# A change to a kernel

A Trainium2 kernel in Tile for eight cores. Each change is traced through the code before it is run; then its result is given, and at the end why.

## The reference

~~~python
import numpy as np
import jax
import jax.numpy as jnp
def _softmax(x, axis=-1):
    return jax.nn.softmax(x, axis=axis)
def _gelu(x):
    return jax.nn.gelu(x, approximate=True)
def _silu(x):
    return jax.nn.silu(x)
def _sigmoid(x):
    return jax.nn.sigmoid(x)
def _layernorm(x, axis=-1, eps=1e-05):
    m = jnp.mean(x, axis=axis, keepdims=True)
    v = jnp.var(x, axis=axis, keepdims=True)
    return (x - m) / jnp.sqrt(v + eps)
def _scatter_add(tgt, idx, src, axis=0):
    return tgt.at[idx].add(src)
def _segment_sum(src, seg, n):
    return jax.ops.segment_sum(src, seg, n)
kernel_name = 'mk_adj_preln_d1_adj_r2_5f6166'
def setup_float32(seed: int=0):
    np.random.seed(seed)
    _w = jnp.asarray
    def _rec_inputs():
        import jax
        import jax.numpy as jnp
        _gk = jax.random.key(0)
        x = 7.22e-05 + 1 * jax.random.normal(jax.random.fold_in(_gk, 1), (64, 128, 1024), jnp.float32)
        _a = jax.random.bernoulli(jax.random.fold_in(_gk, 2), 0.03125, (128, 128))
        _a = jnp.logical_or(_a, jnp.swapaxes(_a, -1, -2))
        _a = jnp.logical_or(_a, jnp.eye(128, dtype=bool))
        _af = _a.astype(jnp.float32)
        _af = _af * jax.random.uniform(jax.random.fold_in(_gk, 3), (128, 128), jnp.float32, 0.05, 0.27663)
        adj = _af
        return (x, adj)
    x, adj = _rec_inputs()
    def _L0_gnn_setup():
        import jax, jax.numpy as jnp
        import numpy as np
        N, B, T = (1024, 16, 128)
        key = jax.random.key(0)
        k1, k2, k3, k4 = jax.random.split(key, 4)
        x = jax.random.normal(k1, (B, T, N), dtype=jnp.float32)
        weight = jax.random.normal(k2, (T, T), dtype=jnp.float32) * (1.0 / np.sqrt(T))
        bias = jax.random.normal(k3, (T,), dtype=jnp.float32) * 0.01
        u = jax.random.uniform(k4, (N * N, 2), dtype=jnp.float32, minval=1e-06, maxval=1.0 - 1e-06)
        gumbel = -jnp.log(-jnp.log(u))
        return {'x': x, 'weight': weight, 'bias': bias, 'gumbel': gumbel}
    _L0_gnn_all = _L0_gnn_setup()
    _L0_gnn_in = {k: v for k, v in _L0_gnn_all.items() if k in ('bias', 'gumbel')}
    del _L0_gnn_all
    return {'x': x, 'adj': adj, 'L0_gnn_bias': _L0_gnn_in['bias'], 'L0_gnn_gumbel': _L0_gnn_in['gumbel']}
def reference_float32(x, adj, L0_gnn_bias, L0_gnn_gumbel):
    import jax
    import jax.numpy as jnp
    def _L0_gnn_ref(x, weight, bias, gumbel):
        import jax, jax.numpy as jnp
        import numpy as np
        N, B, T = (1024, 16, 128)
        xp = jnp.transpose(x, (2, 0, 1))
        n = xp.shape[0]
        xs = jax.lax.stop_gradient(xp)
        x_avg = xs.mean(axis=1)
        x_norm = x_avg / jnp.maximum(jnp.linalg.norm(x_avg, axis=-1, keepdims=True), 1e-12)
        sim = (x_norm @ x_norm.T + 1.0) * 0.5
        sim_flat = sim.reshape(-1)
        score0 = sim_flat + gumbel[:, 0]
        score1 = 1.0 - sim_flat + gumbel[:, 1]
        adj = (score0 > score1).astype(xp.dtype).reshape(n, n)
        adj_sym = jnp.clip(adj + adj.T, 0.0, 1.0)
        nmask = jnp.clip(adj_sym + jnp.eye(n, dtype=xp.dtype), 0.0, 1.0)
        common = nmask @ nmask.T
        max_common = common.max()
        valid = adj_sym * (common > 1.0).astype(xp.dtype) > 0
        struct = jnp.where(valid, common / max_common * common, 0.0)
        W = adj * struct
        deg = W.sum(axis=0)
        dinv = jnp.where(deg > 0, deg ** (-0.5), 0.0)
        Wn = dinv[:, None] * W * dinv[None, :]
        xw = jnp.einsum('nbt,to->nbo', xp, weight)
        out = jnp.einsum('sd,sbt->dbt', Wn, xw) + bias
        return jnp.transpose(out, (1, 2, 0))
    h = jnp.maximum(_layernorm(x, axis=-1), 0.0)
    x = x + _L0_gnn_ref(h, adj, L0_gnn_bias, L0_gnn_gumbel)
    return x
_drawn_inputs = setup_float32
def setup_float32(seed=0):
    import zlib
    import numpy as np
    out = dict(_drawn_inputs(seed))
    spreads = {}
    factors = {'L0_gnn_bias': 6.683, 'L0_gnn_gumbel': 5.902}
    for name, (base, spread) in spreads.items():
        noise = np.random.default_rng([zlib.crc32(name.encode()), seed]).standard_normal(out[name].shape)
        drawn = base * np.exp(spread * noise) if base else spread * noise
        out[name] = jnp.asarray(drawn.astype(out[name].dtype))
    for name, factor in factors.items():
        out[name] = (out[name] * factor).astype(out[name].dtype)
    return out
def setup_inputs():
    return {k: jnp.asarray(v).astype(jnp.bfloat16) for k, v in setup_float32(0).items()}
def reference(**inputs):
    out = reference_float32(**{k: v.astype(jnp.float32) for k, v in inputs.items()})
    return jax.tree.map(lambda v: v.astype(jnp.bfloat16), out)
~~~

## The kernel

This version passes the check below.

~~~python
from concourse import mybir
import concourse.bass as bass
from concourse.libnrt import PhysicalAddress, logical_to_physical_core_id, get_dma_mask_from_physical
G = [list(range(8))]
BF = mybir.dt.bfloat16
F32 = mybir.dt.float32
U8 = mybir.dt.uint8
ALU = mybir.AluOpType
ACT = mybir.ActivationFunctionType
NB = 8
def input_shard_spec():
    return {"x": (("core_a", "core_b", "hbm"), None, None)}
def peers(arm):
    rank = arm.logical % 8
    base = arm.logical - rank
    out = []
    for r in range(8):
        pa = PhysicalAddress.from_phys(logical_to_physical_core_id(base + r))
        out.append((pa.pnc, pa.rid, get_dma_mask_from_physical(arm.pa.phys, pa.phys)))
    return rank, out
def kernel(tc, ins, outs):
    nc = tc.nc
    x, wt, bias, gum = ins["x"], ins["adj"], ins["L0_gnn_bias"], ins["L0_gnn_gumbel"]
    out = outs[0]
    Pool = mybir.EngineType.Pool
    SP = mybir.EngineType.SP
    V, S, T, P = nc.vector, nc.scalar, nc.tensor, nc.gpsimd
    with tc.sbuf_pool(name="sbuf", bufs=1) as pool, tc.psum_pool(name="ps", bufs=7) as pp:
        def bank():
            return pp.tile([128, 512], F32, name="bank")
        def tl(shape, dt, name):
            return pool.tile(shape, dt, name=name)
        xs = tl([128, NB, 1024], BF, "xs")
        u = tl([128, NB, 1024], BF, "u")
        xw = tl([128, 8, NB, 128], BF, "xw")
        recv = tl([128, 7, NB, 1024], BF, "recv")
        slot = lambda i, a, b: recv[:, i, a:b, :].rearrange("p a b -> p (a b)")
        gc = slot(0, 2, 4).rearrange("p (k q j c) -> p k q j c", k=8, q=4, c=2)
        gr = slot(0, 4, 6)
        gp = slot(0, 6, 8).rearrange("p (c k d) -> p c k d", c=2, k=8)
        junk, junk2 = slot(1, 2, 3), slot(1, 4, 5)
        dg = slot(1, 3, 4).rearrange("p (b t) -> p b t", b=NB)
        nm8 = [slot(5, 2 + c, 3 + c).bitcast(U8).rearrange("p (r k d) -> p r k d", r=8, k=2) for c in range(4)]
        nmb = [slot(6, 2 + k, 3 + k) for k in range(6)] + [slot(4, 2 + k, 3 + k) for k in range(2)]
        rv = recv[:].rearrange("p r b n -> p r (b n)").rearrange("p r (q b n) -> p r q b n", q=4, b=NB)
        a2a = tl([128, 8, 128], BF, "a2a")
        hs = tl([128, 8, 128], BF, "hs")
        xnt = tl([128, 128], BF, "xnt")
        xno = tl([128, 128], BF, "xno")
        xna = tl([128, 8, 128], BF, "xna")
        nmo = tl([128, 8, 128], BF, "nmo")
        nmo8 = tl([128, 8, 128], U8, "nmo8")
        adjo = tl([128, 8, 128], BF, "adjo")
        ngd = tl([128, 8, 128], F32, "ngd")
        ngs = tl([128, 8, 128], F32, "ngs")
        cm = ngd
        qt = ngd[:].rearrange("p k d -> p (k d)").rearrange("p (a b) -> p a b", a=2)
        wo = tl([128, 8, 128], BF, "wo")
        wsd = tl([128, 4, 8, 32], BF, "wsd")
        wa = [tl([128, 8, 8, 32], BF, f"wa{q}") for q in range(4)]
        drow = tl([128, 128], F32, "drow")
        q0row = tl([128, 8, 32], F32, "q0row")
        dcol1 = tl([128, 1], F32, "dcol1")
        dcol = tl([128, 8, 1], F32, "dcol")
        idb = tl([128, 128], BF, "idb")
        idn = tl([128, 128], BF, "idn")
        idf = tl([128, 128], F32, "idf")
        onesb = tl([128, 1], BF, "onesb")
        onesf = tl([128, 128], F32, "onesf")
        ebig = tl([128, 128], BF, "ebig")
        wsb = tl([128, 128], BF, "wsb")
        wb = tl([128, NB, 128], BF, "wb")
        bsb = tl([128, 1], F32, "bsb")
        bsbb = tl([128, 1], BF, "bsbb")
        st = tl([128, NB, 2, 6], F32, "st")
        mv = tl([128, NB, 2], F32, "mv")
        rstd = tl([128, NB], F32, "rstd")
        asum = tl([128, NB], F32, "asum")
        nmean = tl([128, NB], F32, "nmean")
        epst = tl([128, 1], F32, "epst")
        sq = tl([128, 128], F32, "sq")
        rn = tl([128, 1], F32, "rn")
        dmask = tl([128, 1], F32, "dmask")
        dtmp = tl([128, 128], F32, "dtmp")
        fl = lambda t, a, b: t[:, a:b, :].rearrange("p k d -> p (k d)")
        pid = nc.sync.partition_id()
        pidp = P.partition_id()
        xv = x.rearrange("b t n -> t b n")
        gcp = gum.rearrange("(q k j z m) c -> q j k z (m c)", q=4, k=8, j=32, z=4)
        gvr = gum.rearrange("(i j) c -> i (j c)", j=1024)
        pa = [(0, 0, 1), (0, 1, 2), (0, 2, 4), (0, 4, 6), (0, 6, 8)]
        pb = [(q, h, h + 4) for q in range(1, 4) for h in (0, 4)]
        res = u[:].rearrange("p b n -> p (b n)").rearrange("p (q b n) -> p q b n", q=4, b=NB)
        q0b = q0row[:].rearrange("p r j -> p (r j)").unsqueeze(1)
        ov = out.rearrange("(r b) t n -> t r b n", r=8)
        def view(t, q, a, b):
            return t[:, q, a:b, :]
        def exchange(cc, base, pieces, barrier):
            n = len(pieces)
            for arm in tc.SwitchCoreId([Pool], n=128):
                rank, ps = peers(arm)
                p = ps[0]
                if rank != 0:
                    for i, pc in enumerate(pieces):
                        cc.remote_dma(view(rv[:, rank - 1], *pc), view(res, *pc), remote_sem=cc.sems[base + (rank - 1) * n + i], pid=p[0], routing_id=p[1], dma_engine_mask=p[2])
                else:
                    if barrier:
                        cc.wait_entry_barrier(synchronizes=[rv[:, :, 1:4]])
                    for i, pc in enumerate(pieces):
                        for r in range(1, 8):
                            cc.wait_inc(cc.sems[base + (r - 1) * n + i], 16 if r < 4 else 8, acquire=[view(rv[:, r - 1], *pc)])
        def write(pieces, regs, engs):
            for arm in tc.Switch(regs, 8):
                if arm == 0:
                    for q, a, b in pieces:
                        for r in (0, 1, 4, 5, 2, 3, 6, 7):
                            src = res if r == 0 else rv[:, r - 1]
                            e = engs[r % len(engs)]
                            e.dma_start(out=ov[:, r, a:b, 256 * q:256 * q + 256], in_=view(src, q, a, b))
        def evac(q, a, n, ps):
            pin = ps[:, 0:256 * n].rearrange("p (b n) -> p b n", b=n)
            xo = xs[:, a:a + n, 256 * q:256 * q + 256]
            if q == 0:
                tt = qt[:, (a // 2) % 2, 256 * (a % 2):256 * (a % 2) + 256 * n].rearrange("p (b n) -> p b n", b=n)
                V.tensor_tensor(out=tt, in0=pin, in1=q0b.broadcast_to([128, n, 256]), op=ALU.mult)
                pin = tt
            V.scalar_tensor_tensor(out=res[:, q, a:a + n, :], in0=pin, scalar=bsb[:, 0:1], in1=xo, op0=ALU.add, op1=ALU.add)
        def main(q, a, n):
            ps = bank()
            for i in range(n):
                for k in range(8):
                    T.matmul(ps[:, 256 * i:256 * i + 256], lhsT=xw[:, k, a + i, :], rhs=wa[q][:, :, k, :], start=i == 0 and k == 0, stop=i == n - 1 and k == 7, skip_group_check=True)
            evac(q, a, n, ps)
        wps = pp.tile([128, 512], F32, name="warm", bufs=1)
        def warm(n):
            for i in range(n):
                T.matmul(wps[:], lhsT=idb[:], rhs=xs[:, 0, 0:512], start=True, stop=True)
        with tc.manual_schedule(), tc.collective(replica_groups=G, shared_outs=[a2a[:], xna[:], dcol[:], q0row[:], rv[:, :, 0]] + nm8 + [w[:] for w in wa], sems=12 + 35) as cc:
            def bcast(dst, src, i, pat="R p f -> S p R f", **kw):
                return cc.remote_dma_broadcast_einops(dst, src, remote_sem=cc.sems[i], **(kw or dict(repeat=pat)))
            for b in range(NB):
                nc.sync.dma_start(out=xs[:, b, :], in_=xv[:, b, :])
                if b == 1:
                    nc.sync.dma_start(out=wsb[:], in_=wt[:, :])
            for q in range(4):
                nc.sync.dma_start(out=gr[32 * q:32 * q + 32, :], in_=gvr[bass.ds(pid * 32 + q * 256, 32), :])
            for q2 in range(4):
                for q in range(4):
                    nc.sync.dma_start(out=gc[32 * q2:32 * q2 + 32, :, q, :, :].rearrange("p k j c -> p k (j c)"), in_=gcp[q2][:, :, q, bass.ds(pid * 64, 64)])
            nc.sync.dma_start(out=bsbb[:], in_=bias.rearrange("(t o) -> t o", o=1))
            def diag(t, v, base):
                P.memset(t[:], base)
                P.affine_select(out=t[:], in_=t[:], compare_op=ALU.not_equal, fill=v, base=0, pattern=[[-1, 128]], channel_multiplier=1)
            diag(idb, 1.0, 0.0)
            diag(idn, -1.0, 0.0)
            diag(idf, 1.0, 0.0)
            diag(ebig, 1e30, 0.0)
            P.memset(onesb[:], 1.0)
            P.memset(onesf[:], 1.0)
            V.memset(epst[:], 1e-5)
            S.activation(out=rstd[:, 0:1], in_=epst[:], func=ACT.Sqrt)
            h0, h1 = bank(), bank()
            col = lambda t, b: t[:, b:b + 1]
            mean = {}
            def dve_sum(b):
                V.tensor_scalar(out=junk2, in0=xs[:, b, :], scalar1=1.0, scalar2=0.0, op0=ALU.mult, op1=ALU.add, accum_out=col(asum, b))
                V.tensor_scalar(out=col(nmean, b), in0=col(asum, b), scalar1=-1.0 / 1024, scalar2=None, op0=ALU.mult)
                mean[b] = (col(nmean, b), ALU.add)
            def act_sum(b):
                S.activation(out=junk, in_=xs[:, b, :], func=ACT.Identity, accum_out=col(asum, b))
                S.activation(out=col(nmean, b), in_=col(asum, b), func=ACT.Copy, scale=-1.0 / 1024)
                mean[b] = (col(nmean, b), ALU.add)
            def act_sq(b):
                S.activation(out=junk, in_=xs[:, b, :], func=ACT.Square, bias=col(nmean, b), accum_out=mv[:, b, 1:2])
                S.activation(out=col(rstd, b), in_=mv[:, b, 1:2], func=ACT.Sqrt, scale=1.0 / 1024, bias=epst[:])
            def bn(b):
                for h in range(2):
                    V.bn_stats(out=st[:, b, h, :], in_=xs[:, b, 512 * h:512 * h + 512])
                V.bn_aggr(out=mv[:, b, :], in_=st[:, b, :, :])
                mean[b] = (mv[:, b, 0:1], ALU.subtract)
            def act_std(b):
                S.activation(out=col(rstd, b), in_=mv[:, b, 1:2], func=ACT.Sqrt, bias=epst[:])
            def mku(b):
                m, op0 = mean[b]
                V.tensor_scalar(out=u[:, b, :].rearrange("p (r q j) -> p r q j", r=8, q=4), in0=xs[:, b, :].rearrange("p (q r j) -> p r q j", q=4, r=8),
                                scalar1=m, scalar2=0.0, op0=op0, op1=ALU.max)
            def rec(b):
                V.reciprocal(out=col(rstd, b), in_=col(rstd, b))
            def mkdg(b, e):
                e.tensor_scalar(out=dg[:, b, :], in0=idb[:], scalar1=col(rstd, b), scalar2=None, op0=ALU.mult)
            def mkwb(b, e):
                e.tensor_scalar(out=wb[:, b, :], in0=wsb[:], scalar1=col(rstd, b), scalar2=None, op0=ALU.mult)
            def hmm(b):
                for h, hp in ((0, h0), (1, h1)):
                    T.matmul(hp[:], lhsT=dg[:, b, :], rhs=u[:, b, 512 * h:512 * h + 512], start=b == 0, stop=b == NB - 1)
            xwps = {}
            def xwmm(b, h):
                ps = xwps[b, h] = bank()
                for i in range(4):
                    k = 4 * h + i
                    T.matmul(ps[:, 128 * i:128 * i + 128], lhsT=u[:, b, 128 * k:128 * k + 128], rhs=wb[:, b, :], start=i == 0, stop=i == 3)
            def xwev(b, h):
                S.copy(xw[:, 4 * h:4 * h + 4, b, :], xwps[b, h][:].rearrange("p (k o) -> p k o", k=4))
            dve_sum(0)
            act_sq(0)
            mku(0)
            bn(1)
            mku(1)
            act_sum(2)
            act_std(1)
            act_sq(2)
            rec(0)
            bn(3)
            mku(3)
            mku(2)
            rec(1)
            rec(2)
            act_sum(4)
            act_std(3)
            act_sq(4)
            mkdg(0, P)
            mkwb(0, P)
            mkdg(1, P)
            mkdg(2, P)
            mkwb(1, P)
            hmm(0)
            warm(2)
            xwmm(0, 0)
            xwmm(0, 1)
            hmm(1)
            hmm(2)
            warm(3)
            bn(5)
            mku(5)
            rec(3)
            mku(4)
            rec(4)
            mkdg(3, P)
            mkdg(4, P)
            hmm(3)
            warm(1)
            hmm(4)
            xwmm(1, 0)
            warm(3)
            act_sum(6)
            act_std(5)
            act_sq(6)
            bn(7)
            mku(7)
            rec(5)
            mku(6)
            act_std(7)
            rec(6)
            mkdg(6, V)
            rec(7)
            mkdg(7, V)
            grv = gr.rearrange("p (q r j c) -> p c q r j", q=4, r=8, c=2)
            for c in range(2):
                for q in range(4):
                    P.tensor_copy(gp[:, c, :, 32 * q:32 * q + 32], grv[:, c, q, :, :])
                if c == 0:
                    mkdg(5, P)
            P.tensor_tensor(out=gp[:, 1, bass.ds(pidp, 1), :], in0=gp[:, 1, bass.ds(pidp, 1), :], in1=ebig[:].unsqueeze(1), op=ALU.subtract)
            hmm(5)
            hmm(6)
            hmm(7)
            V.tensor_copy(fl(hs, 0, 4), h0[:])
            S.copy(fl(hs, 4, 8), h1[:])
            inc = bcast(a2a[:], hs[:], 0, rearrange="R p S f -> S p R f")
            cc.wait_inc(cc.sems[0], inc, acquire=[a2a[:]])
            for b in range(2, 8):
                mkwb(b, V)
            V.tensor_tensor(out=ngd[:].rearrange("p k (q j) -> p k q j", q=4), in0=gc[:, :, :, :, 1], in1=gc[:, :, :, :, 0], op=ALU.subtract)
            gps = [bank(), bank()]
            for k in range(8):
                o = gps[k // 4][:, 128 * (k % 4):128 * (k % 4) + 128]
                T.matmul(o, lhsT=gp[:, 1, k, :], rhs=idb[:], start=k % 4 == 0, stop=False, skip_group_check=True)
                T.matmul(o, lhsT=gp[:, 0, k, :], rhs=idn[:], start=False, stop=k % 4 == 3, skip_group_check=True)
            xwev(0, 0)
            xwev(0, 1)
            xwev(1, 0)
            xwmm(1, 1)
            xwmm(2, 0)
            xwev(1, 1)
            warm(3)
            sp = bank()
            for r in range(8):
                T.matmul(sp[:, 0:128], lhsT=a2a[:, r, :], rhs=idb[:], start=r == 0, stop=r == 7)
            S.activation(out=sq[:], in_=sp[:, 0:128], func=ACT.Square, accum_out=rn[:])
            S.activation(out=rn[:], in_=rn[:], func=ACT.Sqrt)
            V.tensor_scalar(out=rn[:], in0=rn[:], scalar1=6.4e-11, scalar2=None, op0=ALU.max)
            V.reciprocal(out=rn[:], in_=rn[:])
            V.tensor_scalar(out=xnt[:], in0=sp[:, 0:128], scalar1=rn[:], scalar2=None, op0=ALU.mult)
            warm(3)
            npz = bank()
            T.matmul(npz[:, 0:128], lhsT=xnt[:], rhs=idb[:], start=True, stop=True)
            V.tensor_copy(xno[:], npz[:, 0:128])
            inc = bcast(xna[:], xno[:], 1)
            cc.wait_inc(cc.sems[1], inc, acquire=[xna[:]])
            for h in range(2):
                V.tensor_tensor(out=fl(ngs, 4 * h, 4 * h + 4), in0=gps[h][:], in1=fl(ngd, 4 * h, 4 * h + 4), op=ALU.min)
            xwev(2, 0)
            for b, h in ((2, 1), (3, 0), (3, 1)):
                xwmm(b, h)
                xwev(b, h)
            warm(4)
            sims = [bank(), bank()]
            for k in range(8):
                T.matmul(sims[k // 4][:, 128 * (k % 4):128 * (k % 4) + 128], lhsT=xna[:, k, :], rhs=xno[:], start=k % 4 == 0, stop=k % 4 == 3)
            for c in range(4):
                V.tensor_tensor(out=fl(nmo8, 2 * c, 2 * c + 2), in0=sims[c // 2][:, 256 * (c % 2):256 * (c % 2) + 256], in1=fl(ngs, 2 * c, 2 * c + 2), op=ALU.is_gt)
                inc = bcast(nm8[c].rearrange("p r k d -> p r (k d)"), fl(nmo8, 2 * c, 2 * c + 2), 2 + c)
                S.copy(fl(nmo, 2 * c, 2 * c + 2), fl(nmo8, 2 * c, 2 * c + 2))
            for c in range(4):
                cc.wait_inc(cc.sems[2 + c], inc, acquire=[nm8[c]])
            def mkadj(h):
                V.tensor_tensor(out=fl(adjo, 4 * h, 4 * h + 4), in0=sims[h][:], in1=fl(ngd, 4 * h, 4 * h + 4), op=ALU.is_gt)
            def cast(k, e, a=0, b=8):
                o = nmb[k][:, 128 * a:128 * b].rearrange("p (r d) -> p r d", d=128)
                i = nm8[k // 2][:, a:b, k % 2, :]
                (S.copy if e is S else e.tensor_copy)(o, i)
            mkadj(0)
            for b, h in ((4, 0), (4, 1)):
                xwmm(b, h)
                xwev(b, h)
            for b, h in ((5, 0), (5, 1), (6, 0), (6, 1)):
                xwmm(b, h)
            warm(2)
            cast(0, V)
            cast(1, S)
            cast(2, V)
            cast(3, P)
            cast(4, V)
            cast(5, S)
            cast(6, V)
            cast(7, P, 4, 8)
            cast(7, S, 0, 4)
            mkadj(1)
            for b, h in ((5, 0), (5, 1), (6, 0), (6, 1)):
                xwev(b, h)
            cps = [bank(), bank()]
            for k in range(8):
                for m in range(8):
                    T.matmul(cps[m // 4][:, 128 * (m % 4):128 * (m % 4) + 128], lhsT=nmb[k][:, 128 * m:128 * m + 128], rhs=nmo[:, k, :],
                             start=k == 0 and m % 4 == 0, stop=k == 7 and m % 4 == 3, skip_group_check=True)
            def wquart(a, b):
                for h in range(2):
                    V.tensor_tensor(out=cm[:, 4 * h:4 * h + 4, a:b], in0=cps[h][:].rearrange("p (m d) -> p m d", m=4)[:, :, a:b], in1=adjo[:, 4 * h:4 * h + 4, a:b], op=ALU.mult)
            def wsend(q):
                return bcast(wa[q][:].rearrange("p r k j -> p r (k j)"), wsd[:, q, :, :].rearrange("p k j -> p (k j)"), 7 + q)
            wquart(0, 32)
            S.activation(out=wsd[:, 0, :, :], in_=cm[:, :, 0:32], func=ACT.Square)
            incq = wsend(0)
            wquart(32, 128)
            for h in range(2):
                S.activation(out=wo[:, 4 * h:4 * h + 4, 32:128], in_=cm[:, 4 * h:4 * h + 4, 32:128], func=ACT.Square)
            P.tensor_copy(wo[:, :, 0:32], wsd[:, 0, :, :])
            xwmm(7, 0)
            xwmm(7, 1)
            warm(4)
            dpc = bank()
            for k in range(8):
                T.matmul(dpc[:, 0:1], lhsT=wo[:, k, :], rhs=onesb[:, 0:1], start=k == 0, stop=k == 7)
            V.tensor_scalar(out=dcol1[:], in0=dpc[:, 0:1], scalar1=1.0, scalar2=None, op0=ALU.max)
            V.reciprocal(out=dcol1[:], in_=dcol1[:])
            V.tensor_scalar(out=dmask[:], in0=dpc[:, 0:1], scalar1=1.5, scalar2=None, op0=ALU.is_gt)
            S.activation(out=dcol1[:], in_=dcol1[:], func=ACT.Sqrt, scale=dmask[:])
            inc = bcast(dcol[:], dcol1[:], 6)
            cc.wait_inc(cc.sems[6], inc, acquire=[dcol[:]])
            V.tensor_scalar(out=dtmp[:], in0=idf[:], scalar1=dcol1[:], scalar2=None, op0=ALU.mult)
            xwev(7, 0)
            xwev(7, 1)
            warm(3)
            dp = bank()
            T.matmul(dp[:, 0:128], lhsT=onesf[:], rhs=dtmp[:], start=True, stop=True)
            S.copy(drow[:], dp[:, 0:128])
            inc = bcast(q0row[:], drow[:, 0:32], 11)
            cc.wait_inc(cc.sems[11], inc, acquire=[q0row[:]])
            cc.wait_inc(cc.sems[7], incq, acquire=[wa[0][:]])
            warm(4)
            def wscale(q, ks, e):
                for k in ks:
                    if e is S:
                        S.activation(out=wa[q][:, :, k, :], in_=wa[q][:, :, k, :], func=ACT.Copy, scale=dcol[:, k, :])
                    else:
                        V.tensor_scalar(out=wa[q][:, :, k, :], in0=wa[q][:, :, k, :], scalar1=dcol[:, k, :], scalar2=None, op0=ALU.mult)
            def wsc(q):
                db = drow[:, 32 * q:32 * q + 32].unsqueeze(1).broadcast_to([128, 8, 32])
                V.tensor_tensor(out=wsd[:, q, :, :], in0=wo[:, :, 32 * q:32 * q + 32], in1=db, op=ALU.mult)
                wsend(q)
            wscale(0, (0, 1, 2, 4, 5, 6), V)
            wscale(0, (3, 7), S)
            wsc(1)
            V.tensor_copy(bsb[:], bsbb[:])
            main(0, 0, 1)
            main(0, 1, 1)
            main(0, 2, 2)
            main(0, 4, 2)
            main(0, 6, 2)
            exchange(cc, 12, pa, False)
            write(pa, {SP: nc.sync.partition_id(), mybir.EngineType.Activation: nc.scalar.partition_id()}, (nc.sync, nc.scalar))
            wsc(2)
            wsc(3)
            for q in range(1, 4):
                cc.wait_inc(cc.sems[7 + q], incq, acquire=[wa[q][:]])
            for q in range(1, 4):
                wscale(q, range(8), V)
                for a in range(0, 8, 2):
                    main(q, a, 2)
        with tc.collective(replica_groups=G, shared_outs=[rv[:, :, 1:4]], sems=7 * len(pb)) as cc:
            exchange(cc, 0, pb, True)
        write(pb, {SP: nc.sync.partition_id()}, (nc.sync,))
~~~

## The check

Each version is built for the chip and then run in the instruction-level simulator with its race detector on. The run must end, and the outputs must be finite and agree with the reference within bounds. A version can fail by a data race, a semaphore race, a deadlock, NaN or inf, wrong values, a read of memory that it has not written, or a refusal by the build. The simulator fills memory that was never written with NaN and refuses most reads of bytes that still belong to an earlier tile. Tile gives a tile its slot at its first write; tiles of one tag take their slots in the order in which the code first writes them, while other ready work may be reordered; a deadlock over slots is found when the kernel is built. The race detector takes semaphore waits and drains, with what follows from them, as order. Queue order serves between TensorE's matmuls and transposes, except in the row-tile case below; on another engine it does not order a compute instruction's write after an earlier compute instruction's read, whatever the distance. It also counts as data races, when nothing orders them, two engines on one PSUM bank and 32-partition quadrant, reads included; two matmuls from different row tiles of one tiling mode into one bank and quadrant; and two Pool instructions in which different Q7 cores both read or both write the same 16 partitions, the cores being counted from each operand's start partition. A wait on an engine's compute instruction covers its earlier compute instructions. Most reads of SBUF or PSUM bytes last written under another tensor's name are refused, padding included.

## Change 1, to the kernel above

~~~diff
--- before.py
+++ after.py
@@ -44,7 +44,7 @@
         nmb = [slot(6, 2 + k, 3 + k) for k in range(6)] + [slot(4, 2 + k, 3 + k) for k in range(2)]
         rv = recv[:].rearrange("p r b n -> p r (b n)").rearrange("p r (q b n) -> p r q b n", q=4, b=NB)
         a2a = tl([128, 8, 128], BF, "a2a")
-        hs = tl([128, 8, 128], BF, "hs")
+        hs = slot(1, 5, 6).rearrange("p (k d) -> p k d", k=8)
         xnt = tl([128, 128], BF, "xnt")
         xno = tl([128, 128], BF, "xno")
         xna = tl([128, 8, 128], BF, "xna")
@@ -58,8 +58,9 @@
         wo = tl([128, 8, 128], BF, "wo")
         wsd = tl([128, 4, 8, 32], BF, "wsd")
         wa = [tl([128, 8, 8, 32], BF, f"wa{q}") for q in range(4)]
-        drow = tl([128, 128], F32, "drow")
-        q0row = tl([128, 8, 32], F32, "q0row")
+        drow = tl([1, 128], F32, "drow")
+        dall = tl([1, 8, 128], F32, "dall")
+        drw = [ngs[:].rearrange("p k d -> p (k d)")[:, 256 * q:256 * q + 256] for q in range(4)]
         dcol1 = tl([128, 1], F32, "dcol1")
         dcol = tl([128, 8, 1], F32, "dcol")
         idb = tl([128, 128], BF, "idb")
@@ -84,39 +85,37 @@
         dtmp = tl([128, 128], F32, "dtmp")
         fl = lambda t, a, b: t[:, a:b, :].rearrange("p k d -> p (k d)")
         pid = nc.sync.partition_id()
+        pida = S.partition_id()
         pidp = P.partition_id()
         xv = x.rearrange("b t n -> t b n")
         gcp = gum.rearrange("(q k j z m) c -> q j k z (m c)", q=4, k=8, j=32, z=4)
         gvr = gum.rearrange("(i j) c -> i (j c)", j=1024)
-        pa = [(0, 0, 1), (0, 1, 2), (0, 2, 4), (0, 4, 6), (0, 6, 8)]
-        pb = [(q, h, h + 4) for q in range(1, 4) for h in (0, 4)]
+        pieces = [(0, 0, 1), (0, 1, 2), (0, 2, 4), (0, 4, 6), (0, 6, 8)] + [(q, h, h + 4) for q in range(1, 4) for h in (0, 4)]
         res = u[:].rearrange("p b n -> p (b n)").rearrange("p (q b n) -> p q b n", q=4, b=NB)
-        q0b = q0row[:].rearrange("p r j -> p (r j)").unsqueeze(1)
+        q0b = drw[0].unsqueeze(1)
         ov = out.rearrange("(r b) t n -> t r b n", r=8)
         def view(t, q, a, b):
             return t[:, q, a:b, :]
-        def exchange(cc, base, pieces, barrier):
+        def exchange(cc):
             n = len(pieces)
             for arm in tc.SwitchCoreId([Pool], n=128):
                 rank, ps = peers(arm)
                 p = ps[0]
                 if rank != 0:
                     for i, pc in enumerate(pieces):
-                        cc.remote_dma(view(rv[:, rank - 1], *pc), view(res, *pc), remote_sem=cc.sems[base + (rank - 1) * n + i], pid=p[0], routing_id=p[1], dma_engine_mask=p[2])
+                        cc.remote_dma(view(rv[:, rank - 1], *pc), view(res, *pc), remote_sem=cc.sems[(rank - 1) * n + i], pid=p[0], routing_id=p[1], dma_engine_mask=p[2])
                 else:
-                    if barrier:
-                        cc.wait_entry_barrier(synchronizes=[rv[:, :, 1:4]])
+                    cc.wait_entry_barrier(synchronizes=[recv[:]])
                     for i, pc in enumerate(pieces):
                         for r in range(1, 8):
-                            cc.wait_inc(cc.sems[base + (r - 1) * n + i], 16 if r < 4 else 8, acquire=[view(rv[:, r - 1], *pc)])
-        def write(pieces, regs, engs):
+                            cc.wait_inc(cc.sems[(r - 1) * n + i], 16 if r < 4 else 8, acquire=[view(rv[:, r - 1], *pc)])
+        def write(regs, engs):
             for arm in tc.Switch(regs, 8):
                 if arm == 0:
                     for q, a, b in pieces:
                         for r in (0, 1, 4, 5, 2, 3, 6, 7):
                             src = res if r == 0 else rv[:, r - 1]
-                            e = engs[r % len(engs)]
-                            e.dma_start(out=ov[:, r, a:b, 256 * q:256 * q + 256], in_=view(src, q, a, b))
+                            engs[r % len(engs)].dma_start(out=ov[:, r, a:b, 256 * q:256 * q + 256], in_=view(src, q, a, b))
         def evac(q, a, n, ps):
             pin = ps[:, 0:256 * n].rearrange("p (b n) -> p b n", b=n)
             xo = xs[:, a:a + n, 256 * q:256 * q + 256]
@@ -130,12 +129,12 @@
             for i in range(n):
                 for k in range(8):
                     T.matmul(ps[:, 256 * i:256 * i + 256], lhsT=xw[:, k, a + i, :], rhs=wa[q][:, :, k, :], start=i == 0 and k == 0, stop=i == n - 1 and k == 7, skip_group_check=True)
-            evac(q, a, n, ps)
+            return ps
         wps = pp.tile([128, 512], F32, name="warm", bufs=1)
         def warm(n):
             for i in range(n):
                 T.matmul(wps[:], lhsT=idb[:], rhs=xs[:, 0, 0:512], start=True, stop=True)
-        with tc.manual_schedule(), tc.collective(replica_groups=G, shared_outs=[a2a[:], xna[:], dcol[:], q0row[:], rv[:, :, 0]] + nm8 + [w[:] for w in wa], sems=12 + 35) as cc:
+        with tc.manual_schedule(), tc.collective(replica_groups=G, shared_outs=[a2a[:], xna[:], dcol[:], dall[:]] + nm8 + [w[:] for w in wa], sems=12) as cc:
             def bcast(dst, src, i, pat="R p f -> S p R f", **kw):
                 return cc.remote_dma_broadcast_einops(dst, src, remote_sem=cc.sems[i], **(kw or dict(repeat=pat)))
             for b in range(NB):
@@ -266,7 +265,7 @@
             hmm(7)
             V.tensor_copy(fl(hs, 0, 4), h0[:])
             S.copy(fl(hs, 4, 8), h1[:])
-            inc = bcast(a2a[:], hs[:], 0, rearrange="R p S f -> S p R f")
+            inc = bcast(a2a[:], hs, 0, rearrange="R p S f -> S p R f")
             cc.wait_inc(cc.sems[0], inc, acquire=[a2a[:]])
             for b in range(2, 8):
                 mkwb(b, V)
@@ -355,6 +354,10 @@
             for h in range(2):
                 S.activation(out=wo[:, 4 * h:4 * h + 4, 32:128], in_=cm[:, 4 * h:4 * h + 4, 32:128], func=ACT.Square)
             P.tensor_copy(wo[:, :, 0:32], wsd[:, 0, :, :])
+            def sqq(q):
+                S.activation(out=wsd[:, q, :, :], in_=cm[:, :, 32 * q:32 * q + 32], func=ACT.Square)
+                wsend(q)
+            sqq(1)
             xwmm(7, 0)
             xwmm(7, 1)
             warm(4)
@@ -368,45 +371,55 @@
             inc = bcast(dcol[:], dcol1[:], 6)
             cc.wait_inc(cc.sems[6], inc, acquire=[dcol[:]])
             V.tensor_scalar(out=dtmp[:], in0=idf[:], scalar1=dcol1[:], scalar2=None, op0=ALU.mult)
+            dp = bank()
+            T.matmul(dp[0:1, 0:128], lhsT=onesf[:, 0:1], rhs=dtmp[:], start=True, stop=True)
+            S.copy(drow[:], dp[0:1, 0:128])
+            inc = bcast(dall[:], drow[:], 11)
+            cc.wait_inc(cc.sems[11], inc, acquire=[dall[:]])
+            sqq(2)
+            sqq(3)
+            cc.wait_inc(cc.sems[7], incq, acquire=[wa[0][:]])
+            for q in range(1, 4):
+                cc.wait_inc(cc.sems[7 + q], incq, acquire=[wa[q][:]])
             xwev(7, 0)
             xwev(7, 1)
-            warm(3)
-            dp = bank()
-            T.matmul(dp[:, 0:128], lhsT=onesf[:], rhs=dtmp[:], start=True, stop=True)
-            S.copy(drow[:], dp[:, 0:128])
-            inc = bcast(q0row[:], drow[:, 0:32], 11)
-            cc.wait_inc(cc.sems[11], inc, acquire=[q0row[:]])
-            cc.wait_inc(cc.sems[7], incq, acquire=[wa[0][:]])
-            warm(4)
+            warm(6)
             def wscale(q, ks, e):
                 for k in ks:
                     if e is S:
                         S.activation(out=wa[q][:, :, k, :], in_=wa[q][:, :, k, :], func=ACT.Copy, scale=dcol[:, k, :])
                     else:
                         V.tensor_scalar(out=wa[q][:, :, k, :], in0=wa[q][:, :, k, :], scalar1=dcol[:, k, :], scalar2=None, op0=ALU.mult)
-            def wsc(q):
-                db = drow[:, 32 * q:32 * q + 32].unsqueeze(1).broadcast_to([128, 8, 32])
-                V.tensor_tensor(out=wsd[:, q, :, :], in0=wo[:, :, 32 * q:32 * q + 32], in1=db, op=ALU.mult)
-                wsend(q)
-            wscale(0, (0, 1, 2, 4, 5, 6), V)
-            wscale(0, (3, 7), S)
-            wsc(1)
             V.tensor_copy(bsb[:], bsbb[:])
-            main(0, 0, 1)
-            main(0, 1, 1)
-            main(0, 2, 2)
-            main(0, 4, 2)
-            main(0, 6, 2)
-            exchange(cc, 12, pa, False)
-            write(pa, {SP: nc.sync.partition_id(), mybir.EngineType.Activation: nc.scalar.partition_id()}, (nc.sync, nc.scalar))
-            wsc(2)
-            wsc(3)
+            rps = [None, None]
+            def rowmm(q):
+                if q % 2 == 0:
+                    rps[q // 2] = bank()
+                T.matmul(rps[q // 2][:, 256 * (q % 2):256 * (q % 2) + 256], lhsT=onesf[0:1, :], rhs=dall[0:1, :, 32 * q:32 * q + 32], start=q % 2 == 0, stop=True, skip_group_check=True)
+            def wscale2(q, ks):
+                dr = drw[q].rearrange("p (r j) -> p r j", r=8)
+                for k in ks:
+                    V.scalar_tensor_tensor(out=wa[q][:, :, k, :], in0=wa[q][:, :, k, :], scalar=dcol[:, k, :], in1=dr, op0=ALU.mult, op1=ALU.mult)
+            p0 = main(0, 0, 1)
+            rowmm(0)
+            p1 = main(0, 1, 1)
+            S.copy(drw[0], rps[0][:, 0:256])
+            evac(0, 0, 1, p0)
+            evac(0, 1, 1, p1)
+            evac(0, 2, 2, main(0, 2, 2))
             for q in range(1, 4):
-                cc.wait_inc(cc.sems[7 + q], incq, acquire=[wa[q][:]])
+                rowmm(q)
             for q in range(1, 4):
-                wscale(q, range(8), V)
+                V.tensor_copy(drw[q], rps[q // 2][:, 256 * (q % 2):256 * (q % 2) + 256])
+            wscale2(1, range(0, 4))
+            evac(0, 4, 2, main(0, 4, 2))
+            wscale2(1, range(4, 8))
+            evac(0, 6, 2, main(0, 6, 2))
+            for q in range(1, 4):
                 for a in range(0, 8, 2):
-                    main(q, a, 2)
-        with tc.collective(replica_groups=G, shared_outs=[rv[:, :, 1:4]], sems=7 * len(pb)) as cc:
-            exchange(cc, 0, pb, True)
-        write(pb, {SP: nc.sync.partition_id()}, (nc.sync,))
+                    evac(q, a, 2, main(q, a, 2))
+                    if q < 3 and a < 4:
+                        wscale2(q + 1, range(2 * a, 2 * a + 4))
+        with tc.collective(replica_groups=G, shared_outs=[recv[:]], sems=7 * len(pieces)) as cc:
+            exchange(cc)
+        write({SP: pid, mybir.EngineType.Activation: pida}, (nc.sync, nc.scalar))
~~~

### Trace

1. The diff in order.
 - `hs` becomes a view of `recv`, `slot(1, 5, 6)`.
 - `drow` shrinks to [1, 128], `dall` [1, 8, 128] is new, `q0row` goes, and `drw[q]` are four 256-column views of `ngs`.
 - `pida` is new; `pa` and `pb` merge into `pieces` (11); `q0b` reads `drw[0]`.
 - `exchange` and `write` run once, in the second collective, with 77 semaphores; the first keeps 12.
 - `main` returns its bank and `evac` is called separately.
 - `sqq(1..3)` send raw squares on semaphores 8 to 10.
 - `dp` is one row; `dall` is broadcast on semaphore 11.
 - `wsc` and both `wscale(0, ...)` calls go; `rowmm` and `wscale2` arrive; the tail is reordered.

2. Does the new `hs` collide inside `recv`? Row 1 holds `junk` at 2, `dg` at 3 and `junk2` at 4, and index 5 is free. `nm8` lies in row 5, `nmb` in rows 6 and 4, and `gc`, `gr`, `gp` in row 0. The size is 1024 = 8 × 128. `V.tensor_copy(fl(hs, 0, 4), h0[:])` and `S.copy(fl(hs, 4, 8), h1[:])` fill it before the broadcast, and `hs` is passed without `[:]`, being already a view. It is disjoint from its neighbours.

3. Who writes the `drw` bytes before they are read? `drw[0]` is columns 0 to 255 of `ngs`, `drw[3]` columns 768 to 1023. The last old reader is the `is_gt` loop into `nmo8`, long before. `S.copy(drw[0], rps[0][:, 0:256])` precedes `evac(0, 0, 1, p0)` in the code, and `drw[1..3]` are copied before `wscale2(1, ...)`. They are views of the same tensor `ngs`, so tracked accesses order S against V. Closed by those writes.

4. Is the one-row path legal? `T.matmul(dp[0:1, 0:128], lhsT=onesf[:, 0:1], rhs=dtmp[:])` has K = 128, M = 1, N = 128 and yields the column sums of the diagonal, that is, this core's dinv row. `S.copy(drow[:], dp[0:1, 0:128])` writes all of `drow`. The broadcast gives `dall[0, r, d]`, with `cc.wait_inc(cc.sems[11], inc, acquire=[dall[:]])` using that call's own count. `rowmm` uses `lhsT=onesf[0:1, :]`, K = 1, M = 128, and rhs [1, 8, 32], which makes 256 columns. Both operands start at partition 0. This spreads row values to every partition.

5. Do the two groups in one `rps` bank spoil each other? `rowmm(0)` has start True and writes columns 0:256. `rowmm(1)` has start False and writes 256:512 of the same bank. The Trainium skill's PSUM page states that `first_mm` clears the bits of the whole bank over the quadrants written, so columns 256:512 have clear bits and are overwritten. `rowmm(2)` and `rowmm(3)` repeat this in `rps[1]`. Between them S reads columns 0:256 of bank `rps[0]`; Tile's bank tracking puts `rowmm(1)` after that read. The row tile is the same for all four. Values are right.

6. Can the seven `bank` slots block? First writes at the tail run: `dpc`, `dp`, `p0`, `rps[0]`, `p1`, main(0,2), `rps[1]`, main(0,4), main(0,6), and so on. `rps[0]` is released after V copies `drw[1]`, and `rps[1]` after `drw[3]`; both come on V before `wscale2(1, range(0, 4))`. `xwps[7, 0]` and `xwps[7, 1]` are released by `xwev(7, ...)`, which waits on nothing that comes after. At `rps[1]` the live ones are at most two `rps`, `p0`, `p1`, main(0,2) and perhaps the two of b = 7: seven. The next allocation needs a release that depends only on earlier work. No cycle.

7. `sqq` and the old `cm`. `cm` is `ngd`, and `qt` is also `ngd`. `sqq(2)` and `sqq(3)` read `cm` on S before the first `evac` of q = 0 writes `qt` on V; the same tensor gives a tracked write-after-read. `wsd[:, q]` quarters are disjoint, and `sqq` writes q = 1 to 3 while semaphore 7 belongs to q = 0. Waits on `cc.sems[7 + q]` with `incq` for 0 to 3 all stand before use; the four sends are the same broadcast, made through `wsend`, so `incq` fits.

8. The second collective: 7 × 11 = 77 semaphores, index `(rank - 1) * n + i` runs 0 to 76. `recv` is wholly declared in `shared_outs=[recv[:]]`, and `cc.wait_entry_barrier(synchronizes=[recv[:]])` covers it. Remote data from `u` (`res`) follows the last `evac`. The first collective no longer declares `rv[:, :, 0]` and no longer sends into it, so nothing is left over. The writes of `rv` come after the acquires.

9. What scale does each quarter of `wa` receive? The reference needs `dinv[s] * W * dinv[d]`. The tile `wa[q][p, r, k, j]` holds the source p of chunk k and the destination (r, j). The source factor is `dcol[:, k, :]`, the destination factor `drow`. Before the change: q = 0 got the source factor from `wscale(0, (0, 1, 2, 4, 5, 6), V)` and `wscale(0, (3, 7), S)`, and the destination factor from `q0b` in `evac`; q = 1 to 3 got the destination factor in `wsc` and the source one in `wscale`.

10. After the change, for q = 1: `wscale2(1, range(0, 4))` and `range(4, 8)` multiply by `dcol[:, k, :]` and `dr`, both factors, k = 0 to 7. For q = 2: in the loop with q = 1, a = 0 gives k 0 to 3 and a = 2 gives 4 to 7, all before `main(2, ...)`. For q = 3 likewise during q = 2. These are complete.

11. For q = 0: is the source factor applied anywhere? Both `wscale(0, ...)` lines are removed. `wscale` stays defined, but no added or context line calls it. `wscale2` is called only for 1 and `q + 1` with q = 1, 2, never 0. `sqq` is not called for 0; `wsd[:, 0]` is the plain `ACT.Square` of `cm`. `xwev` is a plain `S.copy` and `wb` carries only `rstd`, so the factor is not in `xw` either. `evac` for q = 0 multiplies by `q0b` alone, which is `dinv[d]`.

12. The size of the error: `cm` holds common-neighbour counts where the adjacency is set. With a mask over 1024 nodes the counts are in the hundreds, the squares about 1e4 to 1e5, and the degree some 1e6 to 1e7. A missing `dinv[s]` is then a factor of about a thousand or more, in 256 of every 1024 columns of the output, for all batches. The values stay finite in fp32 and bf16. `xs` added afterwards cannot hide it.

13. Weighing: the aliasing, the slots, the `rps` groups and the merged exchange each close on a printed line. The lost source scaling of quarter 0 is met on every schedule and raises no refusal, race or NaN. The forecast is finite outputs far from the reference in the first quarter of each core's columns.

Verdict before the run: it gives wrong values (chance of passing: 4 in 100).

### Result

The version gave wrong values.

~~~text
AssertionError: relative error 3.889047e+03 > 2e-2
assert 3889.046923874176 < 0.02
~~~

## Trying a fix

Step 11 found this fault: quarter 0 never receives its source factor, and the relative error 3889.05 against 2e-2 is the size step 12 predicts. The two deleted `wscale(0, ...)` calls must stand before `main(0, 0, 1)`; `evac` already supplies the destination factor.

~~~diff
--- before.py
+++ after.py
@@ -391,4 +391,6 @@
                     else:
                         V.tensor_scalar(out=wa[q][:, :, k, :], in0=wa[q][:, :, k, :], scalar1=dcol[:, k, :], scalar2=None, op0=ALU.mult)
+            wscale(0, (0, 1, 2, 4, 5, 6), V)
+            wscale(0, (3, 7), S)
             V.tensor_copy(bsb[:], bsbb[:])
             rps = [None, None]
~~~

All eight chunks of `wa[0]` get `dcol` once, after the acquires of `dcol` and `wa[0]` and before the first matmul reads them; `q0b` adds the other factor. Quarters 1 to 3 already have both. No tile, bank or semaphore is added, and V and S write disjoint chunks as in the passing kernel. The remaining risk is a smaller error in the one-row path or in the merged exchange that the large one hid. Chance of passing: 91 in 100.

The patched version passed the check.

The pass confirms that the missing source factor was the failure, and the patch cures it; the patched version was not run on a chip. It adds no order beyond the data's own and gives up nothing the change set out to do. "must stand before `main(0, 0, 1)`" is too strong for the calls: `rowmm(0)`, the copy to `drw[0]` and then `wscale2(0, range(8))`, all moved ahead of `main(0, 0, 1)` and with the `q0b` product dropped from `evac`, would also supply both factors.

## Why change 1 failed

The reference sets the rule: `Wn = dinv[:, None] * W * dinv[None, :]`, so each quarter of `wa` needs each factor once before its result leaves `evac`. In the passing kernel the two `wscale(0, ...)` calls stood ahead of `main(0, 0, 1)` and protected quarter 0. A chip would compute the same wrong product, since the arithmetic is missing from the program; not run there.

The trace in hindsight. Step 11 decided it, with step 9 supplying the rule. Step 12 is false in its sizes: "the squares about 1e4 to 1e5, and the degree some 1e6 to 1e7". An estimate from the reference: the gumbel factor 5.902 leaves `adj` about 0.54 dense and the symmetric mask about 0.79, so common counts are near 640, squares near 4e5 and degrees near 2e8; the missing factor is then about 1.5e4. Its "about a thousand or more" still holds, and the conclusion is unaffected. Step 1 is loose in placing `write` "in the second collective": only `exchange(cc)` is inside that block, and `write({SP: pid, ...}, ...)` stands after it; nothing turns on this. The patched version's pass shows that the check accepts the `hs` alias, the one-row path, the `rps` groups, the slots and the merged exchange of steps 2 to 8 together; no run tested them one by one.

To carry over. When a change replaces a scaling helper by one called per quarter, list for every quarter which line applies each factor, and look first at the quarter that the new calls leave out.
